# Placement of the routing-probability work in the Vector engine's second block slot of the first feed-forward stage

A Trainium2 kernel in raw Bass, reviewed for correctness before it was run.

## The reference

~~~python
import numpy as np
import jax
import jax.numpy as jnp
def _softmax(x, axis=-1):
    return jax.nn.softmax(x, axis=axis)
def _gelu(x):
    return jax.nn.gelu(x, approximate=True)
def _silu(x):
    return jax.nn.silu(x)
def _sigmoid(x):
    return jax.nn.sigmoid(x)
def _layernorm(x, axis=-1, eps=1e-05):
    m = jnp.mean(x, axis=axis, keepdims=True)
    v = jnp.var(x, axis=axis, keepdims=True)
    return (x - m) / jnp.sqrt(v + eps)
def _scatter_add(tgt, idx, src, axis=0):
    return tgt.at[idx].add(src)
def _segment_sum(src, seg, n):
    return jax.ops.segment_sum(src, seg, n)
kernel_name = 'mk_macaron_d1_jaxref_r8_9a9d88'
def setup_inputs(seed: int=0):
    np.random.seed(seed)
    _w = jnp.asarray
    def _L0_attn_setup():
        import jax, jax.numpy as jnp
        import numpy as np
        B, T, C = (2, 256, 256)
        NH, NKV, HD = (16, 8, 32)
        SOFTCAP = 50.0
        ROPE_BASE = 10000.0
        def _rotate_half(x):
            x1, x2 = (x[..., :x.shape[-1] // 2], x[..., x.shape[-1] // 2:])
            return jnp.concatenate((-x2, x1), axis=-1)
        def _rope_cos_sin(t, head_dim, dtype):
            inv_freq = 1.0 / ROPE_BASE ** (jnp.arange(0, head_dim, 2, dtype=jnp.int32).astype(jnp.float32) / head_dim)
            pos = jnp.arange(t, dtype=jnp.float32)
            freqs = pos[:, None] * inv_freq[None, :]
            emb = jnp.concatenate((freqs, freqs), axis=-1)
            return (jnp.cos(emb).astype(dtype)[None, None], jnp.sin(emb).astype(dtype)[None, None])
        key = jax.random.key(seed)
        ks = jax.random.split(key, 5)
        s = 0.02
        return {'X': jax.random.normal(ks[0], (B, T, C), dtype=jnp.float32), 'Wq': jax.random.normal(ks[1], (C, NH * HD), dtype=jnp.float32) * s, 'Wk': jax.random.normal(ks[2], (C, NKV * HD), dtype=jnp.float32) * s, 'Wv': jax.random.normal(ks[3], (C, NKV * HD), dtype=jnp.float32) * s, 'Wo': jax.random.normal(ks[4], (NH * HD, C), dtype=jnp.float32) * s}
    _L0_attn_in = _L0_attn_setup()
    def _L0_ffn_setup():
        import jax, jax.numpy as jnp
        import numpy as np
        B, S, H = (2, 256, 256)
        E, K, F = (32, 4, 176)
        FS = 704
        EPS = 1e-06
        CAP = 128
        key = jax.random.key(seed)
        ks = jax.random.split(key, 10)
        s = 0.02
        return {'hidden_states': jax.random.normal(ks[0], (B, S, H), jnp.float32), 'w_norm': 1.0 + 0.02 * jax.random.normal(ks[1], (H,), jnp.float32), 'w_router': s * jax.random.normal(ks[2], (H, E), jnp.float32), 'w_gate': s * jax.random.normal(ks[3], (E, H, F), jnp.float32), 'w_up': s * jax.random.normal(ks[4], (E, H, F), jnp.float32), 'w_down': s * jax.random.normal(ks[5], (E, F, H), jnp.float32), 'sw_gate': s * jax.random.normal(ks[6], (H, FS), jnp.float32), 'sw_up': s * jax.random.normal(ks[7], (H, FS), jnp.float32), 'sw_down': s * jax.random.normal(ks[8], (FS, H), jnp.float32), 'w_shared_gate': s * jax.random.normal(ks[9], (H, 1), jnp.float32)}
    _L0_ffn_in = _L0_ffn_setup()
    _d = {'L0_attn_X': _L0_attn_in['X'], 'L0_attn_Wq': _L0_attn_in['Wq'], 'L0_attn_Wk': _L0_attn_in['Wk'], 'L0_attn_Wv': _L0_attn_in['Wv'], 'L0_attn_Wo': _L0_attn_in['Wo'], 'L0_ffn_w_norm': _L0_ffn_in['w_norm'], 'L0_ffn_w_router': _L0_ffn_in['w_router'], 'L0_ffn_w_gate': _L0_ffn_in['w_gate'], 'L0_ffn_w_up': _L0_ffn_in['w_up'], 'L0_ffn_w_down': _L0_ffn_in['w_down'], 'L0_ffn_sw_gate': _L0_ffn_in['sw_gate'], 'L0_ffn_sw_up': _L0_ffn_in['sw_up'], 'L0_ffn_sw_down': _L0_ffn_in['sw_down'], 'L0_ffn_w_shared_gate': _L0_ffn_in['w_shared_gate']}
    _x0 = _d['L0_attn_X']
    _d['L0_attn_X'] = jax.random.normal(jax.random.fold_in(jax.random.key(seed), 1), (16, 256, 256), dtype=_x0.dtype)
    del _x0
    return _d
def reference(L0_attn_X, L0_attn_Wq, L0_attn_Wk, L0_attn_Wv, L0_attn_Wo, L0_ffn_w_norm, L0_ffn_w_router, L0_ffn_w_gate, L0_ffn_w_up, L0_ffn_w_down, L0_ffn_sw_gate, L0_ffn_sw_up, L0_ffn_sw_down, L0_ffn_w_shared_gate):
    def _L0_attn_ref(X, Wq, Wk, Wv, Wo):
        import jax, jax.numpy as jnp
        import numpy as np
        B, T, C = (2, 256, 256)
        NH, NKV, HD = (16, 8, 32)
        SOFTCAP = 50.0
        ROPE_BASE = 10000.0
        def _rotate_half(x):
            x1, x2 = (x[..., :x.shape[-1] // 2], x[..., x.shape[-1] // 2:])
            return jnp.concatenate((-x2, x1), axis=-1)
        def _rope_cos_sin(t, head_dim, dtype):
            inv_freq = 1.0 / ROPE_BASE ** (jnp.arange(0, head_dim, 2, dtype=jnp.int32).astype(jnp.float32) / head_dim)
            pos = jnp.arange(t, dtype=jnp.float32)
            freqs = pos[:, None] * inv_freq[None, :]
            emb = jnp.concatenate((freqs, freqs), axis=-1)
            return (jnp.cos(emb).astype(dtype)[None, None], jnp.sin(emb).astype(dtype)[None, None])
        b, t, c = X.shape
        n_rep = NH // NKV
        q = (X @ Wq).reshape(b, t, NH, HD).transpose(0, 2, 1, 3)
        k = (X @ Wk).reshape(b, t, NKV, HD).transpose(0, 2, 1, 3)
        v = (X @ Wv).reshape(b, t, NKV, HD).transpose(0, 2, 1, 3)
        cos, sin = _rope_cos_sin(t, HD, X.dtype)
        q = q * cos + _rotate_half(q) * sin
        k = k * cos + _rotate_half(k) * sin
        k = jnp.repeat(k, n_rep, axis=1)
        v = jnp.repeat(v, n_rep, axis=1)
        scale = 256.0 ** (-0.5)
        att = jnp.einsum('bhqd,bhkd->bhqk', q, k) * scale
        att = SOFTCAP * jnp.tanh(att / SOFTCAP)
        causal = jnp.tril(jnp.ones((t, t), dtype=bool))
        att = jnp.where(causal[None, None], att, -jnp.inf)
        att = jax.nn.softmax(att, axis=-1)
        y = jnp.einsum('bhqk,bhkd->bhqd', att, v)
        y = y.transpose(0, 2, 1, 3).reshape(b, t, NH * HD)
        return y @ Wo
    def _L0_ffn_ref(hidden_states, w_norm, w_router, w_gate, w_up, w_down, sw_gate, sw_up, sw_down, w_shared_gate):
        import jax, jax.numpy as jnp
        import numpy as np
        B, S, H = (2, 256, 256)
        E, K, F = (32, 4, 176)
        FS = 704
        EPS = 1e-06
        CAP = 128
        inp = hidden_states
        xf = inp.astype(jnp.float32)
        var = jnp.mean(xf * xf, axis=-1, keepdims=True)
        x = (w_norm * (xf * jax.lax.rsqrt(var + EPS))).astype(inp.dtype)
        Bq, Sq, Hq = x.shape
        x = x.reshape(-1, Hq)
        T = Bq * Sq
        logits = x @ w_router
        probs = jax.nn.softmax(logits.astype(jnp.float32), axis=-1)
        w_topk, sel = jax.lax.top_k(probs, K)
        w_topk = w_topk.astype(x.dtype)
        flat_e = sel.reshape(-1)
        order = jnp.argsort(flat_e)
        sorted_e = flat_e[order]
        counts = jnp.zeros((E,), jnp.int32).at[flat_e].add(1)
        starts = jnp.cumsum(counts) - counts
        pos = jnp.arange(T * K) - starts[sorted_e]
        tok = order // K
        valid = pos < CAP
        dest = jnp.where(valid, pos, CAP)
        buf = jnp.zeros((E, CAP + 1, Hq), x.dtype).at[sorted_e, dest].set(x[tok])
        buf = buf[:, :CAP]
        g = jnp.einsum('ech,ehf->ecf', buf, w_gate)
        u = jnp.einsum('ech,ehf->ecf', buf, w_up)
        y = jnp.einsum('ecf,efh->ech', jax.nn.silu(g) * u, w_down)
        wv = w_topk.reshape(-1)[order] * valid.astype(x.dtype)
        gath = y[sorted_e, jnp.minimum(pos, CAP - 1)]
        out = jnp.zeros((T, Hq), x.dtype).at[tok].add(gath * wv[:, None])
        sh = jax.nn.silu(x @ sw_gate) * (x @ sw_up) @ sw_down
        sh = jax.nn.sigmoid(x @ w_shared_gate) * sh
        out = out + sh
        return inp + out.reshape(Bq, Sq, Hq)
    x = L0_attn_X
    x = x + 0.5 * _L0_ffn_ref(_layernorm(x, axis=-1), L0_ffn_w_norm, L0_ffn_w_router, L0_ffn_w_gate, L0_ffn_w_up, L0_ffn_w_down, L0_ffn_sw_gate, L0_ffn_sw_up, L0_ffn_sw_down, L0_ffn_w_shared_gate)
    x = x + _L0_attn_ref(_layernorm(x, axis=-1), L0_attn_Wq, L0_attn_Wk, L0_attn_Wv, L0_attn_Wo)
    x = x + 0.5 * _L0_ffn_ref(_layernorm(x, axis=-1), L0_ffn_w_norm, L0_ffn_w_router, L0_ffn_w_gate, L0_ffn_w_up, L0_ffn_w_down, L0_ffn_sw_gate, L0_ffn_sw_up, L0_ffn_sw_down, L0_ffn_w_shared_gate)
    return x
_drawn_inputs = setup_inputs
def setup_inputs(seed=0):
    import zlib
    import numpy as np
    out = dict(_drawn_inputs(seed))
    spreads = {}
    factors = {'L0_attn_Wq': 8.0,
     'L0_attn_Wk': 8.0,
     'L0_attn_Wv': 3.769,
     'L0_attn_Wo': 3.772,
     'L0_ffn_w_norm': 8.0,
     'L0_ffn_w_router': 8.0,
     'L0_ffn_w_gate': 8.0,
     'L0_ffn_w_up': 8.0,
     'L0_ffn_w_down': 8.0,
     'L0_ffn_sw_gate': 6.956,
     'L0_ffn_sw_up': 6.87,
     'L0_ffn_sw_down': 6.856,
     'L0_ffn_w_shared_gate': 8.0}
    for name, (base, spread) in spreads.items():
        noise = np.random.default_rng([zlib.crc32(name.encode()), seed]).standard_normal(out[name].shape)
        drawn = base * np.exp(spread * noise) if base else spread * noise
        out[name] = jnp.asarray(drawn.astype(out[name].dtype))
    for name, factor in factors.items():
        out[name] = (out[name] * factor).astype(out[name].dtype)
    return out
~~~

## The kernel before

This version passed the check below.

Parts that the change does not touch are left out, as marked.

~~~python
from contextlib import ExitStack
import numpy as np
import concourse.bass as bass
from concourse import mybir
P = 128
F32 = mybir.dt.float32
F32R = mybir.dt.float32r
BF16 = mybir.dt.bfloat16
I32 = mybir.dt.int32
U32 = mybir.dt.uint32
ALU = mybir.AluOpType
ACT = mybir.ActivationFunctionType
AX = mybir.AxisListType
SEQS, SEQ, C = 16, 256, 256
T = SEQS * SEQ
KC = C // P
HEADS, KV_HEADS, HD = 16, 8, 32
REP = HEADS // KV_HEADS
E, TOPK, FE = 32, 4, 176
FS = 704
CAP = 128
LN_EPS, RMS_EPS = 1e-5, 1e-6
BLK = 512
NB = T // BLK
TJ = BLK // P
MT = 6
LAST = FS - 5 * P
GU = 2 * MT - 1
RW = E + 2
PAD = P
UNDERFLOW = -104.0
SOFTCAP = 50.0
QK_SCALE = 256.0 ** -0.5
FD = FE // 2
HELD_W = 4
HELD_ROWS = 6
HELD_Y = 4
HELD_X = 4
ZW = C + E
HELD_F = 3
STORES = (2,) * (HELD_X - 1) + (TJ, 1)
LAST_ORDER = (2, 3, 0, 1)
TILES = T // P
WARM = 36
# ... lines 45 to 318 left out
def ffn(nc, m, tag, acc, front, ins, attention_next=False):
    ctx = ExitStack()
    with ctx:
        def sb(name, shape, dt, scope=ctx):
            return scope.enter_context(nc.sbuf_tensor(f"{name}_{tag}", shape, dt))
        def psum(name, shape):
            return ctx.enter_context(nc.psum_tensor(f"{name}_{tag}", shape, F32))
        signals = []
        begun = {}
        def sem(name, total=0):
            if name not in m.shared:
                m.shared[name] = (nc.alloc_semaphore(name=name), total)
# ... lines 331 to 340 left out
        ROUTES = ((0, 1, 2), (2, 3, 4), (4, 5, 6), (6, 7, None))
        MERGED = 4
        LEAD = 18
        HALVES, THIRDS = 2, 3
        PIECES = GU * HALVES + TJ * THIRDS
        LAST_PIECE = (NB - MERGED) * PIECES
        COMBINED = NB - 1
        SPLITS_FROM = LEAD + 5 * E // 2
        COMBINE_AT = [LAST_PIECE - 12, LAST_PIECE - 9, LAST_PIECE - 7]
# ... lines 350 to 548 left out
        def on_sync(sp, before, following):
# ... lines 550 to 592 left out
            def slot(b, f, r, s):
                if s is not None:
                    load_x(s + 1)
                store_counts(f)
                store_probs(f)
                if b > 0:
                    store_base(b + 3)
                if s is not None:
                    if s + 2 < NB:
                        load_x(s + 2)
                    store_z(s)
                store_counts(r)
                if r == NB - 1:
                    load_ranks()
                if s is not None and s + 1 < NB:
                    store_z(s + 1)
                store_probs(r)
# ... lines 610 to 716 left out
        def on_tensor(pe, before, following):
# ... lines 718 to 790 left out
            def slot(b, f, r, s):
# ... lines 792 to 802 left out
                for c in range(6, GU):
                    chunk(b, c)
                    if c == (GU - 3 if s is None else GU - 1) and b > 0:
                        count(r)
                if s is not None:
                    turn(s)
                down_block(b)
                if b == 0:
                    count(r)
                if s is not None:
                    router(s)
            def slot_behind(f, r, s):
# ... lines 815 to 923 left out
        def on_scalar(act, before, following):
# ... lines 925 to 971 left out
            def slot(b, f, r, s):
# ... lines 973 to 981 left out
                a_hi_part(b, 2)
                if s is not None:
                    make_z(s)
                silu_of(b, 4)
# ... lines 986 to 988 left out
                a_hi_part(b, 5)
                if s is not None:
                    x_hi_parts(s)
                exponentials(r)
                if s is not None:
                    if s + 1 < NB:
                        make_z(s + 1)
# ... lines 996 to 1024 left out
            def followup(p):
# ... lines 1026 to 1029 left out
                if 1 <= p <= LAST_PIECE:
                    b, i = piece_of(p - 1)
                    mt = product_at(i)
                    if mt is not None:
                        a_hi_part(b, mt)
            def silu_expert(e):
                reached(act, gu_done, e + 1)
                at_least(act, prod_done, e - 1)
                nc.scalar.activation(silu_e[:, e % 2, :], gu_ps[:, 0, :], ACT.Silu).then_inc(silu_done, 1)
            def scale(e):
                reached(act, y_ready, e + 1)
                at_least(act, added, 16 * (e - HELD_Y + 1))
                nc.scalar.activation(y[:, e % HELD_Y, :], y_ps, ACT.Copy,
                                     scale=gathered_rows[:, e % HELD_ROWS, C + e:C + e + 1]).then_inc(y_scaled, 1)
            if before:
                slot_behind(*ROUTES[0])
            else:
                begin.on_scalar(act)
                make_z(0)
                weights.high_gate_up(act, 0, 1)
                x_hi_parts(0)
                weights.high_gate_up(act, 1, 4)
                take_logits(0)
                make_z(1)
                weights.high_gate_up(act, 4, 6)
                first_slot(*ROUTES[0])
            for b in range(1, MERGED):
                slot(b, *ROUTES[b])
            for p in range(0, LEAD):
                followup(p)
            for e in range(E):
                silu_expert(e)
                for p in pieces_beside(e):
                    followup(p)
                scale(e)
            for p in range(behind_experts, LAST_PIECE + 1):
                followup(p)
                n = p - SPLITS_FROM
                if attention_weights and 0 <= n < len(attention_weights.splits):
                    attention_weights.high_part(act, n)
                if following:
                    following.scalar_beside(act, LAST_PIECE - p)
        def on_vector(dve, before, following):
            def step(ins_, apart=False):
                front.step(dve, ins_, apart)
            def statistics(r):
                if r < NB:
                    front.statistics(dve, r)
            def top_experts(r):
                reached(dve, logits_ready, r + 1)
                at_least(dve, exps_ready, 2 * r)
                dve.tensor_scalar(gate_in[:], logits[:, :, E], -88.0, None, ALU.max)
                step(dve.reduce_max(row_max[:], logits[:, :, 0:E], AX.X))
                step(dve.tensor_tensor(d[:], logits[:, :, 0:E], row_max[:].unsqueeze(2).to_broadcast([P, TJ, E]),
                                       ALU.subtract))
                dve.tensor_scalar(d[:], d[:], UNDERFLOW, None, ALU.max).then_inc(top_ready, 1)
                reached(dve, top_ready, r + 1)
                for j in range(TJ):
                    ins_ = dve.max(top[:, j, :], d[:, j, :])
                step(ins_, apart=True)
                for j in range(TJ):
                    ins_ = dve.max_index(top_at[:, j, :], top[:, j, :], d[:, j, :])
                step(ins_)
                at_least(dve, pos_ready, r)
                step(dve.tensor_copy(top_f[:].rearrange("p k j -> p j k"), top_at[:, :, 0:TOPK]))
                dve.tensor_tensor(
                    chosen[:], m.iota_e[:].unsqueeze(1).to_broadcast([P, TJ * TOPK, E]),
                    top_f[:].rearrange("p k j -> p (k j)").unsqueeze(2).to_broadcast([P, TJ * TOPK, E]),
                    ALU.is_equal).then_inc(chosen_ready, 1)
            def weigh(r):
                reached(dve, exps_ready, 2 * (r + 1))
                at_least(dve, probs_stored[r % 2], 16 * (r // 2))
                step(dve.reduce_sum(total[:], exps[:], AX.X))
                step(dve.reciprocal(inv_total[:], total[:]))
                dve.scalar_tensor_tensor(out=probs[:, r % 2], in0=exps[:], scalar=0.5,
                                         in1=inv_total[:].unsqueeze(2).to_broadcast([P, TJ, E]), op0=ALU.mult,
                                         op1=ALU.mult).then_inc(probs_ready, 1)
                step(dve.tensor_scalar(gate_den[:], exp_gate[:], 2.0, 2.0, ALU.mult, ALU.add))
                step(dve.reciprocal(half_gate[:, r, :], gate_den[:]))
            def take_counts(r):
                reached(dve, pos_ready, r + 1)
                at_least(dve, counts_stored[r % 2], 16 * (r // 2))
                dve.tensor_copy(counts[:, r % 2, :], upto).then_inc(counted, 1)
            def list_stepped(ins_, n):
                ins_.then_inc(list_step, 1)
                reached(dve, list_step, n)
            def list_bounds():
                slots_ = m.slot_f[:].unsqueeze(1).to_broadcast([P, E8, P])
                reached(dve, starts_ready, 1)
                dve.tensor_scalar(start[:], starts, float(P), None, ALU.min)
                list_stepped(dve.tensor_tensor(end[:], starts, rank[:, :, P - 1], ALU.add), 1)
                dve.tensor_tensor(in_tile[:], slots_, start[:].unsqueeze(2).to_broadcast([P, E8, P]), ALU.is_ge)
                dve.tensor_tensor(to_end[:], slots_, end[:].unsqueeze(2).to_broadcast([P, E8, P]), ALU.is_lt
                                  ).then_inc(list_step, 1)
            def list_inside():
                reached(dve, list_step, 2)
                dve.tensor_tensor(in_tile[:], in_tile[:], to_end[:], ALU.mult)
            def list_tiles():
                list_stepped(dve.tensor_tensor(rank[:], rank[:], start[:].unsqueeze(2).to_broadcast([P, E8, P]), ALU.add), 3)
                dve.tensor_copy(rank[:, :, P - 1], m.tile_f[:].to_broadcast([P, E8])).then_inc(in_tile_ready, 1)
            def list_experts(r):
                s = r % 2
                done = 3 + 2 * r
                reached(dve, listed_ready, r + 1)
                dve.tensor_scalar(below[:, s], listed(r)[:, :, 0:P - 1], m.part_f[:, 0:1], None, ALU.is_le)
                list_stepped(dve.tensor_scalar(absent[:, s], listed(r)[:, :, P - 1], 0.0, m.pad_f[:, 0:1], ALU.is_equal,
                                               ALU.mult), done + 1)
                with nc.allow_low_precision(reason="counts up to 127"):
                    dve.tensor_reduce(local[:, s], below[:, s], AX.X, ALU.add)
                list_stepped(dve.scalar_tensor_tensor(out=token[:, s], in0=listed(r)[:, :, P - 1], scalar=float(P),
                                                      in1=absent[:, s], op0=ALU.mult, op1=ALU.add), done + 2)
                dve.scalar_tensor_tensor(out=slots[:, r * 4:(r + 1) * 4], in0=token[:, s], scalar=-float(P),
                                         in1=local[:, s], op0=ALU.add, op1=ALU.add).then_inc(lists_ready, 1)
            def product(b, mt):
                reached(dve, silu_ready, b * MT + mt + 1)
                reached(dve, gu_ready, b * GU + min(2 * mt + 2, GU))
                at_least(dve, a_hi_ready, b * MT + mt - 1)
                at_least(dve, a_lo_ready, b * MT + mt - 1)
                if mt < MT - 1:
                    dve.tensor_tensor(act_gu[:, mt % 2, :], silu[:, mt % 2, :], gu_bank(b, 2 * mt + 1)[:],
                                      ALU.mult).then_inc(prod_ready, 1)
                else:
                    dve.tensor_tensor(act_gu[0:LAST, mt % 2, :], silu[LAST:P, mt % 2, :], gu_bank(b, 2 * mt)[LAST:P, :],
                                      ALU.mult).then_inc(prod_ready, 1)
            def a_lo_part(b, mt):
                reached(dve, a_hi_ready, b * MT + mt + 1)
                if mt < MT - 1:
                    dve.tensor_tensor(a_lo[:, mt, :], act_gu[:, mt % 2, :], a_hi[:, mt, :].bitcast(F32),
                                      ALU.subtract).then_inc(a_lo_ready, 1)
                else:
                    dve.tensor_tensor(a_hi[LAST:P, mt, :], act_gu[0:LAST, mt % 2, :], a_hi[0:LAST, mt, :].bitcast(F32),
                                      ALU.subtract).then_inc(a_lo_ready, 1)
            def outputs(b, half):
                h = held(b)
                if b < NB - 1:
                    reached(dve, down_ready, 2 * b + half + 1)
                if b < MERGED:
                    reached(dve, base_ready, TJ * (b + 1))
                else:
                    reached(dve, base_stored, 16 * (NB - MERGED))
                if b == NB - 1:
                    reached(dve, reloaded[b - MERGED], 16)
                for j in (2 * half, 2 * half + 1):
                    if b == NB - 1:
                        reached(dve, down_ready, 2 * b + LAST_ORDER.index(j) + 1)
                    if b < MERGED or b == NB - 1:
                        under = base[h] if b < MERGED else back[b - MERGED]
                        dve.scalar_tensor_tensor(out=base[h][:, j, :], in0=down_bank(b, j), scalar=half_gate[:, b, j:j + 1],
                                                 in1=under[:, j, :], op0=ALU.mult, op1=ALU.add).then_inc(out_ready, 1)
                    else:
                        dve.tensor_scalar(base[h][:, j, :], down_bank(b, j), half_gate[:, b, j:j + 1], None,
                                          ALU.mult).then_inc(out_ready, 1)
            def combine(b):
                reached(dve, reloaded[b - MERGED], 16)
                dve.tensor_tensor(base[held(b)], base[held(b)], back[b - MERGED], ALU.add).then_inc(combined, 1)
            def first_slot(f, r, s):
                top_experts(f)
                x_lo_parts(r)
                product(0, 0)
                weights.low_gate_up(dve, 4, 8)
                take_counts(f)
                product(0, 1)
                statistics(s)
                a_lo_part(0, 0)
                product(0, 2)
                weights.low_gate_up(dve, 8, 2 * MT)
                a_lo_part(0, 1)
                product(0, 3)
                weights.low_down(dve)
                a_lo_part(0, 2)
                product(0, 4)
                a_lo_part(0, 3)
                a_lo_part(0, 4)
                product(0, 5)
                a_lo_part(0, 5)
                x_lo_parts(s)
                weigh(f)
                top_experts(r)
                statistics(s + 1)
                outputs(0, 0)
                take_counts(r)
                weigh(r)
                outputs(0, 1)
            def slot(b, f, r, s):
                top_experts(f)
                x_lo_parts(r)
                product(b, 0)
                take_counts(f)
                product(b, 1)
                behind_head = b == 1 and not before
                if behind_head:
                    statistics(s)
                else:
                    weigh(f)
                a_lo_part(b, 0)
                a_lo_part(b, 1)
                product(b, 2)
                if behind_head:
                    product(b, 3)
                top_experts(r)
                if behind_head:
                    weigh(f)
                else:
                    product(b, 3)
                a_lo_part(b, 2)
                if s is None:
                    take_counts(r)
                product(b, 4)
                a_lo_part(b, 3)
                a_lo_part(b, 4)
                product(b, 5)
                if s is not None:
                    take_counts(r)
                a_lo_part(b, 5)
                if s is not None:
                    statistics(s + 1)
                else:
                    list_bounds()
                    list_inside()
                outputs(b, 0)
                if s is not None:
                    x_lo_parts(s)
                weigh(r)
                if s is not None:
                    statistics(s + 2)
                outputs(b, 1)
            def slot_behind(f, r, s):
                before.vector_last_values(dve)
                before.vector_last_low_part(dve)
                product(0, 0)
                statistics(s)
                before.vector_last_residual(dve)
                top_experts(f)
                x_lo_parts(r)
                product(0, 1)
                take_counts(f)
                a_lo_part(0, 0)
                a_lo_part(0, 1)
                product(0, 2)
                before.sequences_stored(dve)
                weigh(f)
                product(0, 3)
                top_experts(r)
                a_lo_part(0, 2)
                product(0, 4)
                a_lo_part(0, 3)
                a_lo_part(0, 4)
                product(0, 5)
                take_counts(r)
                a_lo_part(0, 5)
                statistics(s + 1)
                outputs(0, 0)
                x_lo_parts(s)
                weigh(r)
                statistics(s + 2)
                outputs(0, 1)
            def lead():
                list_tiles()
                for p in range(0, 5):
                    followup(p)
                list_experts(0)
                for p in range(5, 9):
                    followup(p)
                list_experts(1)
                for p in range(9, 13):
                    followup(p)
                list_experts(2)
                for p in range(13, LEAD - 1):
                    followup(p)
                copy_rows(0)
                followup(LEAD - 1)
            def followup(p):
                if 2 <= p <= LAST_PIECE + 1:
                    b, i = piece_of(p - 2)
                    mt = product_at(i)
                    if mt is not None:
                        a_lo_part(b, mt)
                if 1 <= p <= LAST_PIECE:
                    b, i = piece_of(p - 1)
                    mt = product_at(i)
                    if mt is not None:
                        product(b, mt)
                    if b < NB - 1:
                        ends = (GU * HALVES + 2 * THIRDS - 1, PIECES - 1)
                    else:
                        ends = (PIECES - 1, PIECES - 3)
                    for half in range(2):
                        if i == ends[half]:
                            outputs(b, half)
            def copy_rows(e):
                reached(dve, xT_ready, e + 1)
                at_least(dve, gu_done, e - 1)
                for k in range(KC):
                    last = dve.tensor_scalar(xT[:, e % 2, k, :], xT_ps[:, k, :], m.w_norm_pairs[:, k:k + 1], None,
                                             ALU.mult)
                last.then_inc(xT_copied, 1)
            def product_expert(e):
                reached(dve, silu_done, e + 1)
                at_least(dve, prodT_ready, e - 1)
                dve.tensor_tensor(prod[:, e % 2, :], silu_e[:, e % 2, :], gu_ps[:, 1, :], ALU.mult).then_inc(prod_done, 1)
            def copy_products(e):
                reached(dve, prodT_ready, e + 1)
                at_least(dve, y_ready, e - 1)
                dve.tensor_copy(prodT[:, e % 2], prodT_ps).then_inc(prodT_copied, 1)
            if before:
                slot_behind(*ROUTES[0])
            else:
                begin.on_vector(dve)
                statistics(1)
                weights.low_gate_up(dve, 0, 1)
                x_lo_parts(0)
                weights.low_gate_up(dve, 1, 4)
                first_slot(*ROUTES[0])
            for b in range(1, MERGED):
                slot(b, *ROUTES[b])
            lead()
            for e in range(E):
                if e + 1 < E:
                    copy_rows(e + 1)
                first, *middle, last_piece = pieces_beside(e)
                followup(first)
                product_expert(e)
                for p in middle:
                    followup(p)
                copy_products(e)
                followup(last_piece)
                if e < 10 and e % 2 == 0:
                    list_experts(3 + e // 2)
            for p in range(behind_experts, LAST_PIECE + 2):
                followup(p)
                n = p - SPLITS_FROM
                if attention_weights and 0 <= n < len(attention_weights.splits):
                    attention_weights.low_part(dve, n)
                if following:
                    following.vector_beside(dve, LAST_PIECE - p)
                if p in COMBINE_AT:
                    combine(MERGED + COMBINE_AT.index(p))
        def two_banks_taken(pe):
            reached(pe, out_ready, TJ * (NB - 1) + TJ // 2)
        def all_banks_taken(pe):
            reached(pe, out_ready, TJ * NB)
        stage = Stage(signals)
        stage.on_sync, stage.on_gpsimd, stage.on_tensor = on_sync, on_gpsimd, on_tensor
        stage.on_scalar, stage.on_vector = on_scalar, on_vector
        stage.two_banks_taken, stage.all_banks_taken = two_banks_taken, all_banks_taken
        stage.turn, stage.make_z, stage.x_hi_parts, stage.x_lo_parts = turn, make_z, x_hi_parts, x_lo_parts
        stage.front, stage.input_split = front, input_split
        return stage
def attention(nc, m, src, dst, before):
    ctx = ExitStack()
    with ctx:
        def sb(name, shape, dt):
            return ctx.enter_context(nc.sbuf_tensor(f"{name}_at", shape, dt))
        def psum(name, shape):
            return ctx.enter_context(nc.psum_tensor(f"{name}_at", shape, F32))
        signals = []
        def sem(name):
            signals.append(nc.alloc_semaphore(name=f"{name}_at"))
            return signals[-1]
        QT = SEQ // P
        GROUPS = 2
        UNITS = GROUPS * QT
        PIECES = 3
        JH = 4
        PIECE_BANK = (1, 0, 0, 1)
        W = REP * SEQ
        HELD = 6
        turned = sb("turned", [P, PIECES, 2, SEQ], F32)
        by_cos = sb("by_cos", [P, PIECES, 2, SEQ], F32)
        by_sin = sb("by_sin", [P, PIECES, 2, SEQ], F32)
        a = sb("a", [P, QT, C], F32)
        aT_hi = sb("aT_hi", [P, KC, SEQ], F32R)
        aT_lo = sb("aT_lo", [P, KC, SEQ], F32R)
        xn = sb("xn", [P, HELD, QT, C], F32)
        roped = sb("roped", [P, 2, 6, SEQ], F32)
        v = sb("v", [P, 2, QT, C], F32)
        warm = sb("warm", [P, 1], F32)
        stats = sb("stats", [P, QT, 6], F32)
        moments = sb("moments", [P, QT, 2], F32)
        var_in = sb("var_in", [P, QT], F32)
        rstd = sb("rstd", [P, QT], F32)
        back = sb("back", [P, QT], F32)
        shift = sb("shift", [P, QT], F32)
        pv_sb = sb("pv_sb", [P, GROUPS, W], F32)
        BLOCKS = W // HD
        den_T = sb("den_T", [P, BLOCKS, HD], F32)
        inv_T = sb("inv_T", [P, BLOCKS], F32)
        inv_den = sb("inv_den", [P, W], F32)
        y = sb("y", [P, GROUPS, W], F32)
        y_hi = sb("y_hi", [P, GROUPS, W], F32R)
        y_lo = sb("y_lo", [P, GROUPS, W], F32R)
        o_hi = sb("o_hi", [P, 4, C], F32R)
        o_lo = sb("o_lo", [P, 4, C], F32R)
        both = sb("both", [P, GROUPS, JH, REP, P], F32)
        capped = sb("capped", [P, 2, JH, W], F32)
        probs = sb("probs", [P, UNITS, JH, W], F32)
        pj = [psum(f"pj{n}", [P, 2, SEQ]) for n in range(2)]
        scores = psum("scores", [P, JH, W])
        pv = psum("pv", [P, W])
        den = psum("den", [P, W])
        ffn_stored = sem("ffn_stored")
        all_stored = sem("all_stored")
        xn_loaded = [sem(f"xn_loaded{n}") for n in range(HELD)]
        stored = [sem(f"stored{n}") for n in range(HELD)]
        stat = sem("stat")
        marks = sem("marks")
        pool_marks = sem("pool_marks")
        var_ready = sem("var_ready")
        rstd_ready = sem("rstd_ready")
        shift_ready = sem("shift_ready")
        a_ready = sem("a_ready")
# ... lines 1441 to 1543 left out
        def output(b):
            pe.wait_ge(o_lo_ready, 1)
            pe.wait_ge(y_lo_ready, b * GROUPS + 1)
            pe.wait_ge(turned_ready, (b + 3) * PIECES if not isinstance(b, int) else min((b + 3) * PIECES, SEQS * PIECES))
            for t in range(QT):
                for g in range(GROUPS):
# ... lines 1550 to 1557 left out
        def tensor_slot(b, q, behind=True, ahead=True, further=True, following=None):
            score_unit(b, q, 0)
            if behind:
                weighted_values(b - 1, 1 - q, 3)
            if following and not ahead:
                pe.wait_ge(v_copied, SEQS)
                pe.wait_ge(turned_ready, SEQS * PIECES)
                pe.wait_ge(x2_ready, SEQS - 2)
                following.turn(0)
            if ahead:
                project(b + 1, 1 - q, 0)
                project(b + 1, 1 - q, 1)
            if behind and not following:
                denominators(b - 1, 1)
            score_unit(b, q, 1)
            if following:
                denominators(b - 1, 1)
            if ahead:
                project(b + 1, 1 - q, 3, (0,))
            if not behind:
                score_unit(b, q, 2)
                weighted_values(b, q, 0)
# ... lines 1580 to 1589 left out
            score_unit(b, q, 3)
            if following and not ahead:
                following.input_split(pe)
            if behind:
                output(b - 1)
            denominators(b, 0)
            if not behind:
                transposes(b + 2)
            weighted_values(b, q, 2)
# ... lines 1599 to 1769 left out
        def vector_slot(b, following=None):
            behind, further = b > 0, b + 2 < SEQS
            reads = following is not None and further
            if further and b != 1:
                statistics(b + 2)
            turn(b + 1, 0)
            turn(b + 1, 1)
            if behind:
                y_lo_part(b - 1, 0)
                invert(b - 1, 1)
                divide(b - 1, 1)
            if not behind:
                dve.wait_ge(o_hi_ready, 1)
                dve.tensor_tensor(o_lo[:], m.o[:], o_hi[:].bitcast(F32), ALU.subtract).then_inc(o_lo_ready, 1)
# ... lines 1784 to 1795 left out
            if reads:
                following.front.read(dve, 0, 2)
            if not behind:
                statistics(b + 3)
            if further:
# ... lines 1801 to 1955 left out
def build(nc, ins, out):
    m = Memory()
    ctx = ExitStack()
    with ctx:
        def sb(name, shape, dt):
            return ctx.enter_context(nc.sbuf_tensor(name, shape, dt))
# ... lines 1962 to 1987 left out
        m.z_rows = nc.dram_tensor("z_rows", [T + PAD, ZW], F32, kind="Internal").ap()
        m.counts = nc.dram_tensor("counts", [TILES, E, P], BF16, kind="Internal").ap()
        m.acc1 = nc.dram_tensor("acc1", [T + PAD, C], F32, kind="Internal").ap()
        m.x2 = nc.dram_tensor("x2", [T, C], F32, kind="Internal").ap()
# ... lines 1992 to 2016 left out
        def tools(stack, signals, tag):
            def sem(name):
                signals.append(nc.alloc_semaphore(name=f"{name}_{tag}"))
                return signals[-1]
            return lambda name, shape, dt: stack.enter_context(nc.sbuf_tensor(f"{name}_{tag}", shape, dt)), sem
# ... lines 2022 to 2033 left out
NAMES = {"X": "L0_attn_X", "Wq": "L0_attn_Wq", "Wk": "L0_attn_Wk", "Wv": "L0_attn_Wv", "Wo": "L0_attn_Wo",
# ... lines 2035 to 2037 left out
def rotary_tables():
    inv_freq = (np.float32(1.0) / np.float32(10000.0) ** (np.arange(0, HD, 2, dtype=np.float32) / np.float32(HD)))
    freqs = np.arange(SEQ, dtype=np.float32)[:, None] * inv_freq.astype(np.float32)[None, :]
    angle = np.tile(np.concatenate((freqs, freqs), axis=-1).T, (P // HD, 1))
    sign = np.tile(np.repeat(np.array([-1.0, 1.0], np.float32), HD // 2), P // HD)[:, None]
    return np.cos(angle).astype(np.float32), (np.sin(angle) * sign).astype(np.float32)
def kernel(**inputs):
# ... lines 2045 to 2050 left out
    ins = {name: nc.dram_tensor(f"in_{name}", a.shape, mybir.dt.from_np(a.dtype), kind="ExternalInput").ap()
           for name, a in arrays.items()}
    out = nc.dram_tensor("out", [T + PAD, C], F32, kind="ExternalOutput").ap()
# ... lines 2054 to 2057 left out
~~~

## The change

In the first feed-forward stage, block 1 is the slot that runs right behind the kernel's head, and its Vector stream is arranged specially. The change delays `weigh(f)`, which normalises the expert probabilities and forms the shared gate for route f. It now runs after `a_lo_part(b, 4)` and just before `product(b, 5)`, so `product(b, 4)` and three low parts reach the Scalar and Tensor engines sooner. The other slots and the second feed-forward stage keep their order.

~~~diff
--- before.py
+++ after.py
@@ -1226,18 +1226,18 @@
                 product(b, 2)
                 if behind_head:
                     product(b, 3)
                 top_experts(r)
-                if behind_head:
-                    weigh(f)
-                else:
+                if not behind_head:
                     product(b, 3)
                 a_lo_part(b, 2)
                 if s is None:
                     take_counts(r)
                 product(b, 4)
                 a_lo_part(b, 3)
                 a_lo_part(b, 4)
+                if behind_head:
+                    weigh(f)
                 product(b, 5)
                 if s is not None:
                     take_counts(r)
                 a_lo_part(b, 5)
~~~

## The check

The check is the build for the chip, then a run in the instruction-level simulator with its race detector on. The run must end, and the outputs must be finite and agree with the reference within bounds. The ways it can end:

A. it passes
B. a data race: two accesses to the same memory (SBUF, PSUM or DRAM) that nothing orders, a PSUM bank conflict among them
C. a semaphore race: a wait that different increments can meet, or an increment or clear that is not ordered with a wait and can change what the wait sees
D. deadlock or hang: instructions wait on each other for ever, whether the build finds the cycle, the simulator stops, or the run times out
E. NaN or inf turns up in an output or on the way
F. wrong values: finite, but they differ from the reference by more than the check allows
G. a read of memory that was never written or still holds another tile's data, or an access out of bounds
H. the build refuses the kernel: no space, an operand or instruction that the hardware rules do not allow, or a check of the builder such as low-precision accumulation
I. the chip stops the program with an error

## The review, before the run

Only one traced slot changes. `behind_head = b == 1 and not before` holds once, with `ROUTES[1] = (2, 3, 4)`, so f=2, r=3, s=4. The new Vector order is `product(1,3)`, `top_experts(3)`, `a_lo_part(1,2)`, `product(1,4)`, `a_lo_part(1,3)`, `a_lo_part(1,4)`, `weigh(2)`, `product(1,5)`. Every call still happens exactly once, so no increment is gained or lost.

**exps and exp_gate (highest risk).** Scalar writes both in `exponentials`, and `weigh` reads both. The read of `exp_gate` comes after the `probs_ready` increment, so a wait on `probs_ready` alone would not cover it. `top_ready` for route 3 does not cover it either, because `top_experts(3)` precedes `weigh(2)`; that was already so in the old order.

What protects it is Scalar's stream, where `a_hi_part(b, 5)` precedes `exponentials(r)`. That high part consumes `product(1,5)`, and Vector issues the product only after `weigh(2)` has ended in `step(dve.reciprocal(half_gate[:, r, :], gate_den[:]))`. The margin shrinks from several instructions to none, but the edge remains.

**Deadlock through Vector and Scalar.** `weigh(2)` waits for `exps_ready` ≥ 6. `top_experts(3)` already waited for 2·3 = 6, so this adds nothing. If `exponentials(3)` waits for `weigh(2)`, it sits behind `a_hi_part(1,5)`, and `weigh(2)` needs no result of `product(1,5)`. There is no cycle.

**Deadlock through Sync.** `store_probs(2)` now blocks longer, and `store_base(4)`, `load_x(6)`, `store_z(4)` and `store_counts(3)` queue behind it.
- The Vector work now ahead of `weigh(2)` needs silu, high parts and gate/up chunks of block 1.
- Scalar's `make_z(4)` lies on that path. It needs block 4's load, which Sync issued in slot 0 as `load_x(s + 2)` with s=2. Any earlier z store that it needs (2 or 3) is also in slot 0.
- `statistics(5)` uses `load_x(5)`, issued ahead of `store_probs(2)`.
- `statistics(6)` needs `load_x(6)` but comes after `weigh(2)`.

**probs.** `weigh(2)` needs `probs_stored[0]` ≥ 16, given by `store_probs(0)` in slot 0. `weigh(3)` uses the other half. The order of stores on each semaphore is unchanged.

**Step semaphore.** The calls crossed are `a_lo_part` and `product`, neither of which calls `step`. The sequence of stepped instructions is therefore identical, so counts and waits agree as before.

**total, inv_total, gate_den.** Single buffers, reused by `weigh(3)` later in the slot. The steps inside `weigh(2)` close the earlier reads. Safe.

**act_gu.** `product(1,4)` waits for `a_lo_ready` ≥ 6+3 = 9, met by `a_lo_part(1,2)`. `product(1,5)` waits for 10, met by `a_lo_part(1,3)`. Both producers still precede. `a_lo_part(1,4)` waits for `a_hi_ready` ≥ 11, which needs `product(1,4)` and no part of `weigh`. These operations carry their own waits and never relied on the steps of `weigh`.

**Lost transitive order.** `prod_ready` for `product(1,4)` no longer implies that `weigh(2)` is done. Its consumer `a_hi_part(1,4)`, and the down products after it, touch none of `exps`, `exp_gate`, `probs` or `half_gate`.

**half_gate.** `outputs(1, …)` reads row 1, written in the first slot. Row 2 is read in slot 2. Safe.

**PSUM.** `weigh` names no PSUM bank visibly. `product(1,5)` and `take_counts(3)` keep their waits on `gu_ready` and `pos_ready`. The Tensor engine's `count(3)` follows chunk 10 and needs `chosen_ready`, which `top_experts(3)` signals before the moved call.

**Shapes, dtypes, numerics.** Same instructions on the same values.

The least trusted place is the `exp_gate` overwrite, because the body of `exponentials` and Scalar lines 986 to 988 are not shown. The visible `a_hi_part(b, 5)` ahead of `exponentials(r)` closes it.

Chances: A 93%, B 3%, C 1%, D 2%, E 0.2%, F 0.4%, G 0.2%, H 0.1%, I 0.1%.

Forecast: A.

## The result

The version passed the check.

## An earlier try

An earlier version of this change failed with a data race:

~~~text
RaceCondition: Single-core race (core 0)
WRITE(exp_gate_1) without proper synchronization with prior op READ(exp_gate_1) which is DVE instruction #192, but this WRITE is only synchronized with DVE instructions through #191.
Prior Instruction I-9224 : DVE TensorScalarPtr out=[dt.float32@gate_den_1_set:[[4, 128], [1, 4]]] in=[dt.float32@exp_gate_1_set:[[4, 128], [1, 4]], 2, 2] op0=AluOpType.mult reverse0=False op1=AluOpType.add reverse1=False apply_transpose=False is_tensor_scalar_addr=False is_scalar_tensor_tensor=False is_tensor_tensor_scan=False negate_second_output=False  update:S[stat_f1]++1
Current Instruction I-7153 : ACT Activation out=[dt.float32@exp_gate_1_set:[[4, 128], [1, 4]]] in=[dt.float32@gate_in_1_set:[[4, 128], [1, 4]], 0, -1, 0] func=ActivationFunctionType.Exp  update:S[exps_ready]++1
~~~

From that version to this one:

~~~diff
--- before.py
+++ after.py
@@ -1229,24 +1229,24 @@
                 top_experts(r)
                 if not behind_head:
                     product(b, 3)
                 a_lo_part(b, 2)
                 if s is None:
                     take_counts(r)
                 product(b, 4)
                 a_lo_part(b, 3)
                 a_lo_part(b, 4)
+                if behind_head:
+                    weigh(f)
                 product(b, 5)
                 if s is not None:
                     take_counts(r)
                 a_lo_part(b, 5)
-                if behind_head:
-                    weigh(f)
                 if s is not None:
                     statistics(s + 1)
                 else:
                     list_bounds()
                     list_inside()
                 outputs(b, 0)
                 if s is not None:
                     x_lo_parts(s)
                 weigh(r)
~~~

## Which parts matter

Each of these was run through the same check:

- the change without its part at lines 1230 to 1232 (from `if behind_head:`) of the kernel before: failed with a data race ("RaceCondition: Single-core race (core 0) / WRITE(probs_1) without proper synchronization with prior op READ(probs_1) that updates probs_stored0 to 32, but this WRITE only waited on probs_stored0 >= 16. The prior op is SDMA packets on HWDGE queue of SP (qSPDynamicHW) engines 0,1,2,3,4,5,6,7,8,9,10,11,12,13,14,15 (#32 on engine 0). / Prior Instruction I-103 :  SP DMACopy wait:S[probs_ready]>=3 out=[dt.float32@z_rows_set+295168:[[288, 128], [36864, 4], [1, 32]]] in=[dt.float32@probs_1_set:[[256, 128], [32, 4], [1, 32]]] queue=qSPDynamicHW mode=Copy oob_is_e")
- the change without its part at lines 1240 to 1240 (from `product(b, 5)`) of the kernel before: deadlocked ("DeadlockException: Deadlock detected! / simulate(): machine quiescent with 21 timeline(s) still parked — deadlock: /   core 0 I-103: parked on SemWait { wait: SyncWait { sync_type: semaphore, id: 142, ant_name: Some("probs_ready"), wait_mode: sem_ge_imm, wait_value: Some(3), wait_reg: None }, receive_overhead_ns: 0 }")

## Why

The change touches one traced slot: `behind_head = b == 1 and not before`, with `ROUTES[1] = (2, 3, 4)`. There `weigh(2)` now runs between `a_lo_part(1, 4)` and `product(1, 5)`.

**The read of `exp_gate`.** `weigh` signals `probs_ready` on its `scalar_tensor_tensor`. Only after that does it read `exp_gate`, in `step(dve.tensor_scalar(gate_den[:], exp_gate[:], 2.0, 2.0, ALU.mult, ALU.add))`. A Scalar write ordered by `probs_ready` alone is therefore one instruction short.

The earlier try shows this gap. With `weigh(f)` after `a_lo_part(b, 5)`, the detector reported the `Exp` write of `exp_gate_1` against that read. The read was #192, and the write was ordered "only synchronized with DVE instructions through #191". In code order the instruction just before the read is the one that signals `probs_ready`, which fits; the absolute numbers are not counted out here.

In the passing version a second edge closes the gap. Scalar runs `a_hi_part(b, 5)` before `exponentials(r)`, and that high part consumes `product(1, 5)`. Vector now issues the product after all of `weigh(2)`. In the earlier try the product came before `weigh`, and `a_lo_part(1, 5)`, which waits for the high part, did too. So the high part was finished before `weigh(2)` began and ordered nothing.

By reading, one place later, between `product(1, 5)` and `a_lo_part(1, 5)`, would lose the edge as well (not run).

**The store of `probs`.** `weigh(2)` writes half 0 after `at_least(dve, probs_stored[r % 2], 16 * (r // 2))`, which is 16 and is met by `store_probs(0)`. This wait is right only if each route is weighed once.

With the old call left in as well, `weigh(2)` ran twice. The second write "only waited on probs_stored0 >= 16" and so was not ordered behind the read by store I-103, which raises that semaphore to 32. I-103 writes `z_rows` at offset 295168, which is 1024 × 288 + 256: row 1024, column `C`. That is block 2, so I-103 is `store_probs(2)`.

**The count of `probs_ready`.** With the new call left out, route 2 was never weighed, and the run stopped with I-103 parked on `probs_ready` ≥ 3.
- In code order, the first slot gives two increments, from `weigh(0)` and `weigh(1)`.
- Sync's slot 1 runs `store_counts(2)` and then `store_probs(2)`, the waiter.
- The next increment on Vector is `weigh(3)`, near the end of slot 1. It waits for `exps_ready` ≥ 8, hence for `exponentials(3)`.
- If `exponentials(3)` waits for `probs_ready` of `weigh(2)`, as the race message suggests, then `weigh(3)` waits on Scalar, Scalar waits on `weigh(3)`, and the store waits on both.

Vector's own parked wait is not printed, so this last cycle is a reading. The two halves of the edit must in any case go together.

**The products.** `product(1, 4)` needs `a_lo_ready` ≥ 9, given by `a_lo_part(1, 2)`. `product(1, 5)` needs 10, given by `a_lo_part(1, 3)`. Neither waits for anything `weigh` does, and the calls crossed contain no `step`, so the step count is unchanged.

**Not settled.** The bodies of `exponentials`, `a_hi_part` and `front.step` are not printed. No run shows whether the new order is faster.

## On a chip

The race detector judged ordering, and the ordering that closes the `exp_gate` hazard is, by reading, semaphore waits together with Scalar's own program order rather than a timing margin. No chip run is shown, so chip timing, any gain in speed and the exact numerics there stay open.

## The review in hindsight

The forecast of A was right. The deciding step was seeing that the read of `exp_gate` comes after the `probs_ready` increment, "so a wait on `probs_ready` alone would not cover it". The review then found the edge that does cover it: `a_hi_part(b, 5)` precedes `exponentials(r)`, and the product it consumes still follows `weigh(2)`.

The earlier try failed at exactly that read, once the product no longer followed `weigh`. The review also named this as the least trusted place and said that the margin had shrunk to none.

Its account of `probs_stored[0]` ≥ 16 agrees with the tool message from the run that weighed route 2 twice. No real flaw shows.

## What to carry to other kernels

When a block of work moves within one engine's stream, look for reads that come after the block's own signal. Such reads may be ordered only by a later instruction that another engine waits for, and moving the block past that instruction removes the order although every semaphore count stays right. Also check that a moved call is made exactly once: here a second call raced with the store of the first one's result, and a missing call left a store waiting for ever.
